# A change to a kernel

A Trainium2 kernel in raw Bass. Each change is traced through the code before it is run; then its result is given, and at the end why.

## The inputs

From the reference program:

~~~python
kernel_name = 'mk_perceiver_d1_seqx_r8_d2a0ea'
~~~

The reference program's inputs, by name, type and shape:

~~~text
x: float32 [128, 32, 128]
ctx_768: float32 [128, 257, 96]
L0_xattn_Wq: float32 [128, 1024]
L0_xattn_Wk: float32 [96, 1024]
L0_xattn_Wv: float32 [96, 1024]
L0_xattn_Wo: float32 [1024, 128]
L0_xattn_bo: float32 [128]
L0_attn_mix_k: float32 [1, 1, 128]
L0_attn_mix_v: float32 [1, 1, 128]
L0_attn_mix_r: float32 [1, 1, 128]
L0_attn_W_key: float32 [128, 128]
L0_attn_W_value: float32 [128, 128]
L0_attn_W_receptance: float32 [128, 128]
L0_attn_W_output: float32 [128, 128]
L0_attn_time_decay: float32 [16]
L0_attn_time_first: float32 [16]
L0_ffn_Wr: float32 [8, 128]
L0_ffn_br: float32 [8]
L0_ffn_W1: float32 [8, 512, 128]
L0_ffn_b1: float32 [8, 512]
L0_ffn_W2: float32 [8, 128, 512]
L0_ffn_b2: float32 [8, 128]
~~~

## The kernel

This version passes the check below. Parts that the changes do not touch are left out, as marked.

~~~python
from contextlib import ExitStack
import concourse.bass as bass
from concourse import mybir
ALU = mybir.AluOpType
ACT = mybir.ActivationFunctionType
# ... lines 6 to 11 stand in the diff
def wait(eng, sem, value):
    if isinstance(value, int) and value <= 0:
        return
    eng.wait_ge(sem, value)
class Chain:
    def __init__(self, eng, sem):
        self.eng, self.sem, self.base, self.count = eng, sem, 0, 0
    def at(self, base):
        self.base, self.count = base, 0
    def link(self, ins):
        self.count += 1
        ins.then_inc(self.sem, 1)
        self.eng.wait_ge(self.sem, self.base + self.count)
    def mark(self, ins):
        self.count += 1
        ins.then_inc(self.sem, 1)
def perceiver_layer_kernel(nc, x, ctx, Wq, Wk, Wv, Wo, bo, mix_k, mix_v, mix_r, W_key, W_value,
                           W_rec, W_out, decay, first, Wr, br, W1, b1, W2, b2, out):
    B, N, C = x.shape
    _, M, CC = ctx.shape
    HD = Wq.shape[1]
    H = 16
    D = HD // H
    SCALE = float(D) ** -0.5
    TOK = B * N
    G = TOK // P
    GB = P // N
# ... lines 39 to 44 left out
    CH = 8
    CT = G // CH
    SEQ = CT * GB
    T = CT * P
    E = Wr.shape[0]
    FF = W1.shape[1]
    FC = FF // P
# ... lines 52 to 57 stand in the diff
    def sem(name):
# ... lines 59 to 65 stand in the diff
        stats = sb("stats", [P, G, 6])
        mean = sb("mean", [P, G])
        std = sb("std", [P, G])
        rst = sb("rst", [P, G])
        tmpv = sb("tmpv", [P, G])
        varp = sb("varp", [P, G])
        xn = sb("xn", [P, 2, CT, C])
# ... lines 73 to 79 left out
        s_out = sem("s_out")
# ... lines 81 to 125 left out
        s_tab = sem("s_tab")
        s_texp = sem("s_texp")
        s_tdve = sem("s_tdve")
        s_ln2 = sem("s_ln2")
# ... lines 130 to 139 stand in the diff
            return arena.enter_context(nc.sbuf_tensor(name, shape, dt))
        x1h = asb("x1h", [P, TOK], F16)
        x1l = asb("x1l", [P, TOK], F16)
        bob = asb("bob", [P, C])
        Ahi = asb("Ahi", [P, H, CC], F16)
        Alo = asb("Alo", [P, H, CC], F16)
        Bhi = asb("Bhi", [CC, H, C], F16)
        Blo = asb("Blo", [CC, H, C], F16)
        raw = asb("raw", [P, NP2, GB, MC + 1, CC])
# ... lines 149 to 175 left out
        wqT = warena.enter_context(nc.sbuf_tensor("wqT", [P, H // 2, P], F32))
        wkT = warena.enter_context(nc.sbuf_tensor("wkT", [P, H // 2, CC], F32))
        wvT = warena.enter_context(nc.sbuf_tensor("wvT", [P, H // 2, CC], F32))
# ... lines 179 to 181 left out
        def lsb(name, shape, dt=F32):
            return late.enter_context(nc.sbuf_tensor(name, shape, dt))
# ... lines 184 to 200 left out
        dmx = lsb("dmx", [P, T])
        ekv = lsb("ekv", [P, T])
        fab = lsb("fab", [P, 2, T])
        cs = lsb("cs", [P, 2, SEQ, N + 1])
        sraw = lsb("sraw", [P, 2, T])
        scl = lsb("scl", [P, 2, T])
        sst = lsb("sst", [P, 2, T])
        num = lsb("num", [P, T])
# ... lines 209 to 238 stand in the diff
            return buf[:, :, :].rearrange("p (q two) c -> p two q c", two=2)[:, k % 2, 4 * (k // 2):4 * (k // 2) + 4, :]
        def where(it, j):
            return 8 * it + j, 2 * it + j // GB, j % GB, (j // GB) % NP2
        def pe_ctxT(n, s8, s4):
# ... lines 243 to 245 left out
            for half, src in enumerate((chi, clo)):
# ... lines 247 to 284 left out
        def pe_y(g, gp):
            wait(nc.tensor, s_Ol, GB * (g + 1))
# ... lines 287 to 298 left out
        def exists(n, last=B):
            return not isinstance(n, int) or 0 <= n < last
# ... lines 301 to 333 left out
        def act_step(it, j):
            n, g, jj, gp = where(it, j)
            if exists(n - 1):
                wait(nc.scalar, s_PV, n - 2)
                for c in range(MC):
                    wait(nc.scalar, s_T, MC * (n - 1) + c + 1)
                    nc.scalar.activation(Th[:, n_par(j - 1), c, :], bank[4 + c][:, :], ACT.Copy).then_inc(s_Th, 1)
            for t in range(QT):
                if exists(n + 1):
# ... lines 343 to 345 left out
                    nc.scalar.activation(Pe[:, n_par(j + 1), t, :], bank[SB[t]][:, 0:M], ACT.Exp,
                                         bias=nmax[:, n_par(j + 1), t:t + 1],
# ... lines 348 to 350 left out
            if exists(n - 1):
# ... lines 352 to 354 left out
                nc.scalar.activation(Oh[:, ((j - 1) // GB) % NP2, :, ((j - 1) % GB) * N:((j - 1) % GB + 1) * N],
                                     bank[6][0:CC, :].rearrange("p (h t) -> p h t", h=H), ACT.Copy).then_inc(s_Oh, 1)
        def q_view(buf, par, c):
            return buf[:, par, :, c * P:(c + 1) * P].rearrange("p b (h t) -> p h b t", h=QT)
        def act_q(k, par, c):
            wait(nc.scalar, s_q, k + 1)
            wait(nc.scalar, s_S, QT * (k - c) - QT * GB)
            nc.scalar.activation(q_view(qh, par, c), bank[3][0:CC, :].rearrange("p (h b t) -> p h b t", h=QT, b=GB),
                                 ACT.Copy).then_inc(s_qh, 1)
        def dve_q(k, par, c):
            wait(nc.vector, s_qh, k + 1)
            nc.vector.tensor_tensor(q_view(ql, par, c), bank[3][0:CC, :].rearrange("p (h b t) -> p h b t", h=QT, b=GB),
                                    q_view(qh, par, c), ALU.subtract).then_inc(s_ql, 1)
        def dve_step(it, j):
# ... lines 369 to 371 left out
            for kind, t in (("max", 0), ("max", 1), ("low", 0), ("max", 2), ("low", 1), ("max", 3)):
                if kind == "low" and exists(n - 1):
                    wait(nc.vector, s_Th, MC * (n - 1) + t + 1)
                    nc.vector.tensor_tensor(Tl[:, n_par(j - 1), t, :], bank[4 + t][:, :], Th[:, n_par(j - 1), t, :],
                                            ALU.subtract).then_inc(s_Tl, 1)
# ... lines 377 to 390 left out
            if exists(n - 1):
                wait(nc.vector, s_Oh, n)
                sl = (slice(None), ((j - 1) // GB) % NP2, slice(None), slice(((j - 1) % GB) * N, ((j - 1) % GB + 1) * N))
                nc.vector.tensor_tensor(Ol[sl], bank[6][0:CC, :].rearrange("p (h t) -> p h t", h=H), Oh[sl],
                                        ALU.subtract).then_inc(s_Ol, 1)
            if jj == 1 and exists(g - 1, G):
                wait(nc.vector, s_y, g)
                tile = X[:, bass.ds(g - 1, 1), :].rearrange("p o c -> p (o c)")
                nc.vector.tensor_tensor(tile, tile, bank[3][:, 0:C], ALU.add).then_inc(s_res, 1)
# ... lines 400 to 411 left out
        def pool_step(it, j):
            n, g, jj, gp = where(it, j)
            if exists(n + 1):
# ... lines 415 to 423 left out
                nc.gpsimd.tensor_tensor(e12[:, par, 0:R3:2, :], lastcol.unsqueeze(1).broadcast_to([P, 2, QT]),
                                        one[:, 0:1].unsqueeze(2).broadcast_to([P, 2, QT]), ALU.mult).then_inc(s_ehi, 1)
                wait(nc.gpsimd, s_ehi, n + 2)
                nc.gpsimd.tensor_tensor(e12[:, par, 1, :], lastcol, e12[:, par, 0, :], ALU.subtract).then_inc(s_elo, 1)
            if exists(n + 4):
                if (j + 4) % GB == 0:
                    wait(nc.gpsimd, s_ctx[((j + 4) // GB) % NP2], 32 * (it + 1 + ((j + 4) // GB - ((j + 4) // GB) % NP2) // NP2))
                pool_prep(n + 4, (j + 4) % NC8, ((j + 4) // GB) % NP2, (j + 4) % GB)
        def pipeline(eng, step):
            for j in range(-1, 7):
                step(0, j)
            with eng.Fori(1, B // 8 - 1) as it:
                for j in range(-1, 7):
                    step(it, j)
            for j in range(-1, 10):
                step(B // 8 - 1, j)
        def over_chunks(eng):
            def run(body):
                body(0)
# ... lines 443 to 448 stand in the diff
            def _(i):
                for t in range(CT):
                    nc.vector.bn_stats(stats[:, bass.ds(CT * i + t, 1), :].rearrange("p o s -> p (o s)"),
                                       X[:, bass.ds(CT * i + t, 1), :].rearrange("p o c -> p (o c)"))\
                        .then_inc(chain.sem, 1)
            chain.at(base + G)
            nc.vector.wait_ge(chain.sem, base + G)
            chain.mark(nc.vector.tensor_tensor(tmpv[:, :], stats[:, :, 1], stats[:, :, 4], ALU.add))
# ... lines 457 to 461 left out
        def dve_rstd(chain, phase):
            nc.vector.tensor_tensor(varp[:, :], varp[:, :], tmpv[:, :], ALU.add).then_inc(s_var, 1)
# ... lines 464 to 485 left out
        def _(sp):
            sp.dma_start(X[:, :, :], xt_dram).then_inc(s_x, 16)
            sp.dma_start(wq_r[:, :], Wq).then_inc(s_w, 16)
            sp.dma_start(wk_r[:, :], Wk).then_inc(s_w, 16)
            sp.dma_start(wv_r[:, :], Wv).then_inc(s_w, 16)
            sp.dma_start(wo_r[:, :, :], Wo.rearrange("(a p) c -> p a c", p=P)).then_inc(s_w, 16)
            sp.dma_start(bob[:, :], bo.rearrange("(o c) -> o c", o=1).broadcast_to([P, C])).then_inc(s_bo, 16)
            sp.dma_start(c256[:, :], ctx[:, LAST, :]).then_inc(s_c256, 16)
            sp.wait_ge(s_raw0, 2)
            def load_ctx(g, par):
                b0 = GB * g
                wait(sp, s_clo, GB * (g - 1))
                sp.dma_start(raw[:, par, :, 0:MC, :], ctx_main[:, bass.ds(b0, GB), :, :]).then_inc(s_ctx[par], 16)
                sp.dma_start(raw[0:1, par, :, MC, :], ctx[bass.ds(b0, GB), LAST:M, :].rearrange("b o c -> o b c"))\
                    .then_inc(s_ctx[par], 16)
            def load_z(g, par):
                wait(sp, s_PV, GB * (g - 1))
                for t in range(QT):
                    sp.dma_start(Z[t:LR:QT, par, :, t, :], zdram[:, bass.ds(GB * g, GB), :]).then_inc(s_z[par], 16)
            load_ctx(0, 0)
            load_ctx(1, 1)
            sp.wait_ge(s_ch, 2)
            for r, part in enumerate((c256h, c256h, c256l)):
                sp.dma_start(zdram[r], part[:, :]).then_inc(s_zd, 16)
            sp.wait_ge(s_zd, 16 * R3)
# ... lines 511 to 516 left out
            sp.wait_ge(s_res, G)
            for i, w in enumerate((W_key, W_value, W_rec, W_out)):
                sp.dma_start(w2r[:, i, :], w).then_inc(s_w2, 16)
            for i, m in enumerate((mix_k, mix_v, mix_r)):
                sp.dma_start(mix[:, i:i + 1], col(m)).then_inc(s_w2, 16)
# ... lines 522 to 541 stand in the diff
            nc.gpsimd.memset(one[:, :], 1.0).then_inc(s_id, 1)
            nc.gpsimd.memset(raw[:, :, :, MC, :], 0.0).then_inc(s_raw0, 1)
            nc.gpsimd.memset(Z[:, :, :, :, :], 0.0).then_inc(s_raw0, 1)
            pool.wait_ge(s_id, 2)
            nc.gpsimd.affine_select(out=identf[:, :], in_=identf[:, :], compare_op=ALU.not_equal, fill=1.0,
                                    base=0, pattern=[[-1, P]], channel_multiplier=1).then_inc(s_const, 1)
            pool.wait_ge(s_const, 1)
            nc.gpsimd.tensor_copy(ident[:, :], identf[:, :]).then_inc(s_const, 1)
# ... lines 550 to 553 left out
            nc.gpsimd.tensor_tensor(c256l[:, :], c256[:, :], c256h[:, :], ALU.subtract).then_inc(s_ch, 1)
# ... lines 555 to 558 left out
            pool.wait_ge(s_xn1, CH)
            nc.gpsimd.tensor_tensor(X[:, :, :], X[:, :, :], bob[:, :].unsqueeze(1).broadcast_to([P, G, C]), ALU.add)\
                .then_inc(s_bo, 1)
            pipeline(nc.gpsimd, pool_step)
            pool.wait_ge(s_res, G)
            nc.gpsimd.iota(tt[:, :], pattern=[[1, N + 1]], base=0, channel_multiplier=0,
                           allow_small_or_imprecise_dtypes=True).then_inc(s_tab, 1)
            nc.gpsimd.iota(desc[:, :], pattern=[[-1, E]], base=E, channel_multiplier=0,
# ... lines 567 to 582 stand in the diff
                pool.wait_ge(s_m["xc"], i + 1)
                for k in range(3):
                    last = nc.gpsimd.tensor_tensor(tmp3[:, k, :].rearrange("p (s n) -> p s n", n=N), xT33[:, :, 0:N],
                                                   omm[:, k:k + 1].unsqueeze(2).broadcast_to([P, SEQ, N]), ALU.mult)
                last.then_inc(s_m["tmp"], 1)
                for k in range(2):
                    pool.wait_ge(s_m["cs"], 2 * i + k + 1)
# ... lines 590 to 595 stand in the diff
            for k in range(6):
                act.wait_ge(s_wT, k + 1)
                dst, w = ((wqT, P), (wkT, CC), (wvT, CC))[k // 2]
                nc.scalar.activation(dst[:, 4 * (k % 2):4 * (k % 2) + 4, :],
                                     bank[k % 2][:, 0:4 * w].rearrange("p (a c) -> p a c", a=4), ACT.Copy)\
                    .then_inc(s_wTc, 1)
            for k in range(8):
# ... lines 603 to 607 left out
                else:
                    nc.scalar.activation(heads(Bhi, k - 4),
                                         bank[2 + k % 2][0:CC, :].rearrange("p (a c) -> p a c", a=4), ACT.Copy)\
                        .then_inc(s_abh, 1)
            @over_chunks(act)
            def _(i):
                act.wait_ge(s_x1T, i + 1)
                nc.scalar.activation(x1h[:, bass.ds(T * i, T)], bank[4][:, :], ACT.Copy).then_inc(s_x1h, 1)
            for c in range(QT):
# ... lines 617 to 622 stand in the diff
            nc.scalar.activation(nlw[:, :], dcy[:, :], ACT.Exp).then_inc(s_texp, 1)
            act.wait_ge(s_tdve, 1)
            act.wait_ge(s_tab, 1)
            nc.scalar.activation(apw[:, :], tt[:, :], ACT.Exp, scale=nlw2[:, 0:1])\
                .then_inc(s_texp, 1)
            @over_chunks(act)
            def _(i):
                act.wait_ge(s_m["xT"], i + 1)
                wait(act, s_m["mix"], i)
                nc.scalar.activation(xT33[:, :, 1:N + 1], bank[0][:, :].rearrange("p (s n) -> p s n", n=N), ACT.Copy)\
                    .then_inc(s_m["xc"], 1)
                act.wait_ge(s_m["kvr"], 3 * i + 1)
                wait(act, s_m["res"], i)
# ... lines 636 to 664 stand in the diff
            pe.wait_ge(s_w, 16 * 4)
            for k in range(6):
                src, w = ((wq_r, P), (wk_r, CC), (wv_r, CC))[k // 2]
                wait(pe, s_wTc, k - 1)
                for a in range(4):
                    p = 4 * (k % 2) + a
                    last = nc.tensor.transpose(bank[k % 2][:, a * w:(a + 1) * w], src[:, p * P:(p + 1) * P],
                                               identf[0:w, 0:w])
                last.then_inc(s_wT, 1)
            pe.wait_ge(s_wTc, 6)
            for k in range(8):
                wait(pe, s_abl, k - 1)
                for a in range(4):
                    lo, pair = (k % 2) * D, (k % 4) // 2 * 4 + a
# ... lines 679 to 690 left out
            pe.wait_ge(s_x1l, CH)
            pe.wait_ge(s_abl, 8)
            pe_ctxT(0, 0, 0)
            for c in range(QT):
                pe_q(c, c, slice(0, P))
            pe.wait_ge(s_ql, QT)
            pipeline(nc.tensor, pe_step)
            pe.wait_ge(s_res, G)
            pe.wait_ge(s_w2, 16 * (7 + 2 * HS))
# ... lines 700 to 707 stand in the diff
                pe_norm_T(0, 0, s_m["xT"])
                for k in range(3):
                    pe.wait_ge(s_m["mix"], i + 1)
                    nc.tensor.matmul(bank[1 + k][:, :], w2T[:, k, :], xm3[:, k, :], start=True, stop=True)\
                        .then_inc(s_m["kvr"], 1)
                pe.wait_ge(s_m["ek"], i + 1)
                nc.tensor.matmul(bank[4][:, :], blk[:, :], ek[:, :], start=True, stop=True).then_inc(s_m["sum"], 1)
                pe.wait_ge(s_m["o"], i + 1)
                for t in range(CT):
# ... lines 717 to 765 stand in the diff
            dve.wait_ge(s_x, 16)
            dve_stats(chain, 0)
            dve_rstd(chain, 1)
            for k in range(8):
                dve.wait_ge(s_abh, k + 1)
                if k < 4:
                    nc.vector.scalar_tensor_tensor(heads(Alo, k), bank[2 + k % 2][:, 0:4 * CC].rearrange("p (a c) -> p a c", a=4),
                                                   SCALE, heads(Ahi, k), ALU.mult, ALU.subtract).then_inc(s_abl, 1)
                else:
                    nc.vector.tensor_tensor(heads(Blo, k - 4), bank[2 + k % 2][0:CC, :].rearrange("p (a c) -> p a c", a=4),
                                            heads(Bhi, k - 4), ALU.subtract).then_inc(s_abl, 1)
            @over_chunks(dve)
            def _(i):
# ... lines 779 to 781 left out
                nc.vector.tensor_tensor(x1l[:, bass.ds(T * i, T)], bank[4][:, :], x1h[:, bass.ds(T * i, T)],
                                        ALU.subtract).then_inc(s_x1l, 1)
# ... lines 784 to 788 left out
            dve.wait_ge(s_res, G)
            base = LS
            dve_stats(chain, base)
            dve_rstd(chain, 2)
            dve.wait_ge(s_w2, 16 * (7 + 2 * HS))
            chain.link(nc.vector.tensor_scalar(omm[:, :], mix[:, :], -1.0, 1.0, ALU.mult, ALU.add))
            dve.wait_ge(s_texp, 1)
# ... lines 796 to 802 stand in the diff
            def _(i):
                m.at(per * i)
                dve_norm(i, 0, s_m["xn"])
                dve.wait_ge(s_m["tmp"], i + 1)
                for k in range(3):
                    last = nc.vector.scalar_tensor_tensor(xm3[:, k, :].rearrange("p (s n) -> p s n", n=N),
# ... lines 809 to 811 left out
                last.then_inc(s_m["mix"], 1)
                v3 = lambda a: a.rearrange("p (s n) -> p s n", n=N)
                inv = iap[:, 1:N + 1].unsqueeze(1).broadcast_to([P, SEQ, N])
                dve.wait_ge(s_m["ek"], i + 1)
                dve.wait_ge(s_m["kvr"], 3 * i + 2)
                m.link(nc.vector.tensor_tensor(ekv[:, :], ek[:, :], bank[2][:, :], ALU.mult))
                m.mark(nc.vector.tensor_tensor(v3(fab[:, 0, :]), v3(ekv[:, :]), inv, ALU.mult))
                dve.wait_ge(s_m["sum"], i + 1)
                m.link(nc.vector.tensor_tensor(v3(fab[:, 1, :]), v3(bank[4][:, :]), inv, ALU.mult))
                wait(dve, s_m["st"], 2 * i)
                for k in range(2):
# ... lines 823 to 825 left out
                    last.then_inc(s_m["cs"], 1)
                for k in range(2):
                    dve.wait_ge(s_m["st"], 2 * i + k + 1)
                    m.link(nc.vector.tensor_scalar(scl[:, k, :], sraw[:, k, :], -FMAX, FMAX, ALU.max, ALU.min))
                    m.link(nc.vector.scalar_tensor_tensor(sst[:, k, :], sraw[:, k, :], FMAX, scl[:, k, :],
                                                          ALU.is_le, ALU.mult))
                m.mark(nc.vector.scalar_tensor_tensor(num[:, :], ekv[:, :], nlw[:, 1:2], sst[:, 0, :], ALU.mult, ALU.add))
                m.link(nc.vector.scalar_tensor_tensor(den[:, :], bank[4][:, :], nlw[:, 1:2], sst[:, 1, :],
                                                      ALU.mult, ALU.add))
                m.link(nc.vector.tensor_scalar(dmx[:, :], den[:, :], 1e-6, None, ALU.max))
                dve.wait_ge(s_m["er"], i + 1)
                m.link(nc.vector.scalar_tensor_tensor(rec[:, :], er[:, :], 1.0, dmx[:, :], ALU.add, ALU.mult))
                m.link(nc.vector.reciprocal(den[:, :], rec[:, :]))
# ... lines 839 to 876 stand in the diff
        'L0_ffn_Wr', 'L0_ffn_br', 'L0_ffn_W1', 'L0_ffn_b1', 'L0_ffn_W2', 'L0_ffn_b2']
_OUTS = [((128, 32, 128), 'float32')]
def kernel(**inputs):
    import numpy as _np
# ... lines 881 to 895 left out
~~~

## The check

Each version is built for the chip and then run in the instruction-level simulator with its race detector on. The run must end, and the outputs must be finite and agree with the reference within bounds. A version can fail by a data race, a semaphore race, a deadlock, NaN or inf, wrong values, a read of memory that it has not written, or a refusal by the build. The simulator fills memory that was never written with NaN and refuses most reads of bytes that still belong to an earlier tile.

## Change 1, to the kernel above

~~~diff
--- before.py
+++ after.py
@@ -6,6 +6,8 @@
 AX = mybir.AxisListType
 F32 = mybir.dt.float32
 F16 = mybir.dt.float16
+I32 = mybir.dt.int32
+U32 = mybir.dt.uint32
 P = 128
 EPS = 1e-5
 FMAX = 3.4028234663852886e38
@@ -52,6 +54,10 @@
     HS = C // H
     R3 = 3
     LR = R3 * QT
+    RW = C + 3
+    NT = G + E
+    UN = 4
+    FAR = 1 << 20
     top = ExitStack()
     def sb(name, shape, dt=F32):
         return top.enter_context(nc.sbuf_tensor(name, shape, dt))
@@ -59,7 +65,8 @@
         return top.enter_context(nc.semaphore(name))
     with top:
         bank = [top.enter_context(nc.psum_tensor(f"bank{i}", [P, 512], F32)) for i in range(8)]
-        X = sb("X", [P, G, C])
+        R = sb("R", [P, G, RW])
+        X = R[:, :, 0:C]
         identf = sb("identf", [P, P])
         one = sb("one", [P, 1])
         ident = sb("ident", [P, P], F16)
@@ -130,10 +137,26 @@
         s_m = {n: sem("m_" + n) for n in ("xn", "xT", "xc", "tmp", "mix", "kvr", "ek", "er", "er1", "sum",
                                           "cs", "st", "o", "y", "res", "ch")}
         s_w3 = sem("s_w3")
-        s_w3e = [sem(f"s_w3e{i}") for i in range(2)]
+        s_w3r = sem("s_w3r")
         s_w3T = sem("s_w3T")
-        s_w3Tc = sem("s_w3Tc")
-        s_f = {n: sem("f_" + n) for n in ("xn", "xT", "xc", "lg", "h", "hr", "y", "acc", "ch", "eq")}
+        s_w3h = sem("s_w3h")
+        s_w3l = sem("s_w3l")
+        s_small = sem("s_small")
+        s_smallT = sem("s_smallT")
+        s_ftab = sem("s_ftab")
+        s_fill = sem("s_fill")
+        s_row = sem("s_row")
+        s_hot = sem("s_hot")
+        s_cnt = sem("s_cnt")
+        s_pos = sem("s_pos")
+        s_te = sem("s_te")
+        s_sorted = sem("s_sorted")
+        s_route = sem("s_route")
+        s_ysum = sem("s_ysum")
+        s_f = {n: sem("f_" + n) for n in ("xn", "xT", "xc", "lg", "rt")}
+        s_xs = [sem(f"s_xs{u}") for u in range(4)]
+        s_store = [sem(f"s_store{u}") for u in range(4)]
+        s_t = {n: sem("t_" + n) for n in ("xn", "xT", "xh", "xl", "h", "hr", "hh", "hl", "y", "sum", "out")}
         block = top.enter_context(nc.Block())
         arena = ExitStack()
         def asb(name, shape, dt=F32):
@@ -209,30 +232,61 @@
         den = lsb("den", [P, T])
         rec = lsb("rec", [P, T])
         oT = lsb("oT", [P, T])
-        w1r = lsb("w1r", [P, 2, FC, C])
-        w2fr = lsb("w2fr", [P, 2, FF])
-        W1T = lsb("W1T", [P, E, FF])
-        W2T = lsb("W2T", [P, E, FC, C])
+        w1r = lsb("w1r", [P, FC, C])
+        w2fr = lsb("w2fr", [P, FF])
+        W1h = lsb("W1h", [P, E, FF], F16)
+        W1l = lsb("W1l", [P, E, FF], F16)
+        W2h = lsb("W2h", [P, E, FF], F16)
+        W2l = lsb("W2l", [P, E, FF], F16)
         wrr = lsb("wrr", [E, C])
         wrT = lsb("wrT", [P, E])
         brb = lsb("brb", [P, E])
         b1r = lsb("b1r", [E * FC, P])
         b1T = lsb("b1T", [P, E * FC])
-        b2r = lsb("b2r", [1, E * C])
-        ones1 = lsb("ones1", [1, P])
+        b2b = lsb("b2b", [P, E, C])
         desc = lsb("desc", [P, E])
+        tri = lsb("tri", [P, P], F16)
+        onesh = lsb("onesh", [P, P], F16)
+        onesr = lsb("onesr", [P, G])
+        kk = lsb("kk", [P, E, G])
+        ti = lsb("ti", [P, NT, E])
+        fill = lsb("fill", [P, RW])
         x3T = lsb("x3T", [P, T])
-        lg = lsb("lg", [P, CT, E])
-        eq = lsb("eq", [P, CT, E])
-        wt = lsb("wt", [P, CT, E])
-        mx = lsb("mx", [P, CT])
-        hb = lsb("hb", [P, 2, FC, T])
+        lg = lsb("lg", [P, G, E])
+        eq = lsb("eq", [P, G, E])
+        wt = lsb("wt", [P, G, E])
+        hot = lsb("hot", [P, G, E], F16)
+        mx = lsb("mx", [P, G])
+        cnt = lsb("cnt", [P, G, E])
+        run = lsb("run", [P, G, E])
+        before = lsb("before", [P, G, E])
+        slot = lsb("slot", [P, G, E])
+        gt = lsb("gt", [P, E, G])
+        tiles = lsb("tiles", [P, E])
+        ends = lsb("ends", [P, E])
+        offs = lsb("offs", [P, E])
+        ge = lsb("ge", [P, NT, E])
+        te = lsb("te", [P, NT])
+        tei = lsb("tei", [P, NT], I32)
+        posf = lsb("posf", [P, G])
+        pos = lsb("pos", [P, G], U32)
+        xs = lsb("xs", [P, UN, RW])
+        xsn = lsb("xsn", [P, 2, C])
+        xsh = lsb("xsh", [P, 2, P], F16)
+        xsl = lsb("xsl", [P, 2, P], F16)
+        hr = lsb("hr", [P, 2, FC, P])
+        hh = lsb("hh", [P, 2, FC, P], F16)
+        hl = lsb("hl", [P, 2, FC, P], F16)
+        ysum = lsb("ysum", [P, 2, C])
+        yout = lsb("yout", [P, UN, C])
+        idx = lsb("idx", [P, UN], U32)
         late.close()
         bankh = [b[:, :].bitcast(F16) for b in bank]
         zdram = nc.dram_tensor("last_rows", [R3, B, CC], F16, kind="Internal").ap()
         SB = (0, 1, 2, 0)
         xt_dram = x.rearrange("(g b) n c -> (b n) g c", b=GB)
-        out_dram = out.rearrange("(g b) n c -> (b n) g c", b=GB)
+        out_rows = out.rearrange("b n c -> (b n) c")
+        sorted_rows = nc.dram_tensor("sorted_rows", [NT * P, RW], F32, kind="Internal").ap()
         ctx_main = ctx[:, 0:MC * P, :].rearrange("b (p s) c -> p b s c", s=MC)
         col = lambda a: a.rearrange("a b c -> c (a b)")
         def heads(buf, k):
@@ -443,6 +497,14 @@
                 with eng.Fori(1, CH) as i:
                     body(i)
             return run
+        def over_tiles(eng, step):
+            for u in range(-1, 2 * UN - 1):
+                step(0, u)
+            with eng.Fori(2, NT // UN) as it:
+                for u in range(-1, UN - 1):
+                    step(it, u)
+            for u in (UN - 1, UN):
+                step(NT // UN - 1, u)
         LS = G + 6 + 5
         def dve_stats(chain, base):
             @over_chunks(nc.vector)
@@ -522,20 +584,29 @@
             for i, v in enumerate((decay, first)):
                 for a in range(HS):
                     sp.dma_start(dcy[a:P:HS, i:i + 1], v.rearrange("(h o) -> h o", o=1)).then_inc(s_w2, 16)
-            sp.dma_start(wrr[:, :], Wr).then_inc(s_w3, 16)
+            sp.dma_start(wrr[:, :], Wr).then_inc(s_small, 16)
+            sp.dma_start(b1r[:, :], b1.rearrange("e (f p) -> (e f) p", p=P)).then_inc(s_small, 16)
             sp.dma_start(brb[:, :], br.rearrange("(o e) -> o e", o=1).broadcast_to([P, E])).then_inc(s_w3, 16)
-            sp.dma_start(b1r[:, :], b1.rearrange("e (f p) -> (e f) p", p=P)).then_inc(s_w3, 16)
-            sp.dma_start(b2r[:, :], b2.rearrange("(o e) d -> o (e d)", o=1)).then_inc(s_w3, 16)
-            for e in range(E):
-                if e >= 2:
-                    sp.wait_ge(s_w3T, 1 + 2 * (e - 1))
-                sp.dma_start(w1r[:, e % 2, :, :], W1[e].rearrange("(f p) d -> p f d", p=P)).then_inc(s_w3e[e % 2], 16)
-                sp.dma_start(w2fr[:, e % 2, :], W2[e]).then_inc(s_w3e[e % 2], 16)
+            sp.dma_start(b2b[:, :, :], b2.rearrange("(o e) d -> o e d", o=1).broadcast_to([P, E, C])).then_inc(s_w3, 16)
+            sp.wait_ge(s_ftab, 7)
+            sp.dma_start(sorted_rows.rearrange("(t p) c -> p t c", p=P),
+                         fill[:, :].unsqueeze(1).broadcast_to([P, NT, RW])).then_inc(s_fill, 16)
             @over_chunks(sp)
             def _(i):
-                sp.wait_ge(s_f["acc"], E * (i + 1))
-                sp.dma_start(out_dram[:, bass.ds(CT * i, CT), :], X[:, bass.ds(CT * i, CT), :]).then_inc(s_out, 16)
-            sp.wait_ge(s_out, 16 * CH)
+                wait(sp, s_w3T, 2 * i)
+                sp.dma_start(w1r[:, :, :], W1[bass.ds(i, 1)].rearrange("e (f p) d -> p (e f) d", p=P)).then_inc(s_w3r, 16)
+                sp.dma_start(w2fr[:, :], W2[bass.ds(i, 1)].rearrange("e d f -> d (e f)")).then_inc(s_w3r, 16)
+            sp.wait_ge(s_sorted, 16 * G)
+            def load_tile(s, u):
+                wait(sp, s_t["sum"], s - UN + 1)
+                sp.dma_start(xs[:, u, :], sorted_rows[bass.ds(P * s, P), :]).then_inc(s_xs[u], 16)
+            for u in range(UN):
+                load_tile(u, u)
+            with sp.Fori(1, NT // UN) as i:
+                for u in range(UN):
+                    load_tile(UN * i + u, u)
+            for u in range(UN):
+                sp.wait_ge(s_store[u], 16 * (NT // UN))
         @block.gpsimd
         def _(pool):
             nc.gpsimd.memset(identf[:, :], 0.0).then_inc(s_id, 1)
@@ -567,16 +638,30 @@
                            allow_small_or_imprecise_dtypes=True).then_inc(s_tab, 1)
             nc.gpsimd.memset(xT33[:, :, :], 0.0).then_inc(s_tab, 1)
             nc.gpsimd.memset(cs[:, :, :, :], 0.0).then_inc(s_tab, 1)
-            nc.gpsimd.memset(ones1[:, :], 1.0).then_inc(s_tab, 1)
             nc.gpsimd.memset(onesn[:, :], 1.0).then_inc(s_tab, 1)
             nc.gpsimd.memset(blk[:, :], 1.0).then_inc(s_tab, 1)
-            pool.wait_ge(s_tab, 7)
+            pool.wait_ge(s_tab, 6)
             bv = blk[:, :].rearrange("p (h a) -> p h a", a=HS)
             nc.gpsimd.affine_select(out=bv, in_=bv, compare_op=ALU.is_ge, fill=0.0, base=0,
                                     pattern=[[-HS, H], [0, HS]], channel_multiplier=1).then_inc(s_tab, 1)
-            pool.wait_ge(s_tab, 8)
+            pool.wait_ge(s_tab, 7)
             nc.gpsimd.affine_select(out=bv, in_=bv, compare_op=ALU.is_ge, fill=0.0, base=HS - 1,
                                     pattern=[[HS, H], [0, HS]], channel_multiplier=-1).then_inc(s_tab, 1)
+            nc.gpsimd.memset(tri[:, :], 1.0).then_inc(s_ftab, 1)
+            nc.gpsimd.memset(onesh[:, :], 1.0).then_inc(s_ftab, 1)
+            nc.gpsimd.memset(onesr[:, :], 1.0).then_inc(s_ftab, 1)
+            nc.gpsimd.memset(fill[:, 0:RW - 1], 0.0).then_inc(s_ftab, 1)
+            nc.gpsimd.iota(kk[:, :, :], pattern=[[0, E], [P, G]], base=0, channel_multiplier=0,
+                           allow_small_or_imprecise_dtypes=True).then_inc(s_ftab, 1)
+            nc.gpsimd.iota(ti[:, :, :], pattern=[[1, NT], [0, E]], base=0, channel_multiplier=0,
+                           allow_small_or_imprecise_dtypes=True).then_inc(s_ftab, 1)
+            nc.gpsimd.iota(fill[:, RW - 1:RW], pattern=[[1, 1]], base=FAR, channel_multiplier=1,
+                           allow_small_or_imprecise_dtypes=True).then_inc(s_ftab, 1)
+            nc.gpsimd.iota(R[:, :, RW - 1], pattern=[[P, G]], base=0, channel_multiplier=1,
+                           allow_small_or_imprecise_dtypes=True).then_inc(s_ftab, 1)
+            pool.wait_ge(s_ftab, 8)
+            nc.gpsimd.affine_select(out=tri[:, :], in_=tri[:, :], compare_op=ALU.is_gt, fill=0.0, base=0,
+                                    pattern=[[1, P]], channel_multiplier=-1).then_inc(s_ftab, 1)
             @over_chunks(nc.gpsimd)
             def _(i):
                 pool.wait_ge(s_tdve, 1)
@@ -590,6 +675,27 @@
                     nc.gpsimd.tensor_tensor(sraw[:, k, :].rearrange("p (s n) -> p s n", n=N), cs[:, k, :, 0:N],
                                             apw[:, 0:N].unsqueeze(1).broadcast_to([P, SEQ, N]), ALU.mult)\
                         .then_inc(s_m["st"], 1)
+            pool.wait_ge(s_fill, 16)
+            pool.wait_ge(s_row, 2)
+            pool.wait_ge(s_pos, 1)
+            for g in range(G):
+                nc.gpsimd.indirect_dma_start(sorted_rows, bass.IndirectOffsetOnAxis(ap=pos[:, g:g + 1], axis=0),
+                                             R[:, g, :], None, bounds_check=NT * P - 1).then_inc(s_sorted, 16)
+            def pool_tile(it, u):
+                s = UN * it + u
+                if exists(s, NT):
+                    wait(pool, s_t["hh"], s + 1)
+                    wait(pool, s_t["y"], s - 1)
+                    nc.gpsimd.tensor_tensor(hl[:, u % 2, :, :], hr[:, u % 2, :, :], hh[:, u % 2, :, :], ALU.subtract)\
+                        .then_inc(s_t["hl"], 1)
+                if exists(s - 1, NT):
+                    pass
+                    pool.wait_ge(s_sorted, 16 * G)
+                    v = (u - 1) % UN
+                    nc.gpsimd.indirect_dma_start(out_rows, bass.IndirectOffsetOnAxis(ap=idx[:, v:v + 1], axis=0),
+                                                 yout[:, v, :], None, bounds_check=TOK - 1, oob_is_err=False)\
+                        .then_inc(s_store[v], 16)
+            over_tiles(pool, pool_tile)
         @block.scalar
         def _(act):
             act_std(1)
@@ -617,6 +723,9 @@
                 act_q(c, 0, c)
             pipeline(nc.scalar, act_step)
             act_std(2)
+            act.wait_ge(s_smallT, 1)
+            nc.scalar.activation(wrT[:, :], bank[0][:, 0:E], ACT.Copy).then_inc(s_smallT, 1)
+            nc.scalar.activation(b1T[:, :], bank[0][:, E:E + E * FC], ACT.Copy).then_inc(s_smallT, 1)
             act.wait_ge(s_w2T, 1)
             nc.scalar.activation(w2T[:, :, :].rearrange("p a c -> p (a c)"), bank[1][:, :], ACT.Copy).then_inc(s_w2Tc, 1)
             act.wait_ge(s_w2, 16 * (7 + 2 * HS))
@@ -636,29 +745,34 @@
                 nc.scalar.activation(ek[:, :], bank[1][:, :], ACT.Exp).then_inc(s_m["ek"], 1)
                 act.wait_ge(s_m["kvr"], 3 * i + 3)
                 nc.scalar.activation(er[:, :], bank[3][:, :], ACT.Exp, scale=-1.0).then_inc(s_m["er"], 1)
+                for k, dst in enumerate((W1h, W2h)):
+                    act.wait_ge(s_w3T, 2 * i + k + 1)
+                    nc.scalar.activation(dst[:, bass.ds(i, 1), :].rearrange("p o f -> p (o f)"), bank[6 + k][:, :],
+                                         ACT.Copy).then_inc(s_w3h, 1)
             act_std(3)
-            act.wait_ge(s_w3T, 1)
-            nc.scalar.activation(wrT[:, :], bank[0][:, 0:E], ACT.Copy).then_inc(s_w3Tc, 1)
-            nc.scalar.activation(b1T[:, :], bank[0][:, E:E + E * FC], ACT.Copy).then_inc(s_w3Tc, 1)
-            for e in range(E):
-                act.wait_ge(s_w3T, 2 + 2 * e)
-                nc.scalar.activation(W1T[:, e, :], bank[1][:, :], ACT.Copy).then_inc(s_w3Tc, 1)
-                act.wait_ge(s_w3T, 3 + 2 * e)
-                nc.scalar.activation(W2T[:, e, :, :].rearrange("p f c -> p (f c)"), bank[2][:, :], ACT.Copy)\
-                    .then_inc(s_w3Tc, 1)
-            act.wait_ge(s_w3Tc, 2 + 2 * E)
             @over_chunks(act)
             def _(i):
                 act.wait_ge(s_f["xT"], i + 1)
-                wait(act, s_f["y"], E * i)
+                wait(act, s_f["rt"], i)
                 nc.scalar.activation(x3T[:, :], bank[0][:, :], ACT.Copy).then_inc(s_f["xc"], 1)
-                for e in range(E):
-                    if e >= 2:
-                        act.wait_ge(s_f["y"], E * i + e - 1)
+            act.wait_ge(s_te, 1)
+            act.wait_ge(s_f["lg"], CH)
+            def act_tile(it, u):
+                s = UN * it + u
+                if exists(s, NT):
+                    e = act.value_load(tei[0:1, bass.ds(s, 1)], min_val=0, max_val=E - 1)
+                    wait(act, s_t["h"], s + 1)
+                    wait(act, s_t["hl"], s - 1)
+                    act.wait_ge(s_smallT, 3)
                     for f in range(FC):
-                        act.wait_ge(s_f["h"], E * FC * i + FC * e + f + 1)
-                        nc.scalar.activation(hb[:, e % 2, f, :], bank[2 + f][:, :], ACT.Relu,
-                                             bias=b1T[:, FC * e + f:FC * e + f + 1]).then_inc(s_f["hr"], 1)
+                        last = nc.scalar.activation(hr[:, u % 2, f, :], bank[2 + u % 2][:, f * P:(f + 1) * P], ACT.Relu,
+                                                    bias=b1T[:, bass.ds(FC * e + f, 1)])
+                    last.then_inc(s_t["hr"], 1)
+                if exists(s + 1, NT):
+                    wait(act, s_t["xT"], s + 2)
+                    wait(act, s_t["h"], s)
+                    nc.scalar.activation(xsh[:, (u + 1) % 2, :], bank[(u + 1) % 2][:, 0:P], ACT.Copy).then_inc(s_t["xh"], 1)
+            over_tiles(act, act_tile)
         @block.tensor
         def _(pe):
             pe.wait_ge(s_const, 2)
@@ -700,8 +814,12 @@
             for a in range(4):
                 last = nc.tensor.transpose(bank[1][:, a * P:(a + 1) * P], w2r[:, a, :], identf[:, :])
             last.then_inc(s_w2T, 1)
+            pe.wait_ge(s_small, 32)
+            nc.tensor.transpose(bank[0][:, 0:E], wrr[:, :], identf[0:E, 0:E])
+            nc.tensor.transpose(bank[0][:, E:E + E * FC], b1r[:, :], identf[0:E * FC, 0:E * FC]).then_inc(s_smallT, 1)
             pe.wait_ge(s_w2Tc, 1)
-            pe.wait_ge(s_tab, 9)
+            pe.wait_ge(s_smallT, 3)
+            pe.wait_ge(s_tab, 8)
             @over_chunks(pe)
             def _(i):
                 pe.wait_ge(s_m["xn"], i + 1)
@@ -717,49 +835,63 @@
                     last = nc.tensor.matmul(bank[5][:, t * P:(t + 1) * P], oT[:, t * P:(t + 1) * P], w2T[:, 3, :],
                                             start=True, stop=True)
                 last.then_inc(s_m["y"], 1)
-            pe.wait_ge(s_w3, 16 * 4)
-            pe.wait_ge(s_m["res"], CH)
-            nc.tensor.transpose(bank[0][:, 0:E], wrr[:, :], identf[0:E, 0:E])
-            nc.tensor.transpose(bank[0][:, E:E + E * FC], b1r[:, :], identf[0:E * FC, 0:E * FC]).then_inc(s_w3T, 1)
-            for e in range(E):
-                pe.wait_ge(s_w3e[e % 2], 32 * (e // 2 + 1))
-                wait(pe, s_w3Tc, 2 + 2 * e if e else 0)
+                pe.wait_ge(s_w3r, 32 * (i + 1))
+                wait(pe, s_w3l, 2 * i)
                 for f in range(FC):
-                    last = nc.tensor.transpose(bank[1][:, f * P:(f + 1) * P], w1r[:, e % 2, f, :], identf[:, :])
+                    last = nc.tensor.transpose(bank[6][:, f * P:(f + 1) * P],
+                                               w1r[:, f, :], identf[:, :])
                 last.then_inc(s_w3T, 1)
                 for f in range(FC):
-                    last = nc.tensor.transpose(bank[2][:, f * P:(f + 1) * P], w2fr[:, e % 2, f * P:(f + 1) * P],
+                    last = nc.tensor.transpose(bank[7][:, f * P:(f + 1) * P],
+                                               w2fr[:, f * P:(f + 1) * P],
                                                identf[:, :])
                 last.then_inc(s_w3T, 1)
-            pe.wait_ge(s_w3Tc, 2 + 2 * E)
             @over_chunks(pe)
             def _(i):
                 pe.wait_ge(s_f["xn"], i + 1)
                 pe_norm_T(0, 0, s_f["xT"])
                 pe.wait_ge(s_f["xc"], i + 1)
+                wait(pe, s_f["lg"], i)
                 for t in range(CT):
                     last = nc.tensor.matmul(bank[1][:, t * E:(t + 1) * E], x3T[:, t * P:(t + 1) * P], wrT[:, :],
                                             start=True, stop=True)
-                last.then_inc(s_f["lg"], 1)
-                for e in range(E + 1):
-                    if e < E:
-                        for f in range(FC):
-                            if e:
-                                pe.wait_ge(s_f["hr"], E * FC * i + FC * (e - 1) + f + 1)
-                            nc.tensor.matmul(bank[2 + f][:, :], W1T[:, e, f * P:(f + 1) * P], x3T[:, :],
-                                             start=True, stop=True).then_inc(s_f["h"], 1)
-                    if e:
-                        y = e - 1
-                        pe.wait_ge(s_f["hr"], E * FC * i + FC * e)
-                        if y >= 2:
-                            pe.wait_ge(s_f["acc"], E * i + y - 1)
-                        for t in range(CT):
-                            o = bank[6 + y % 2][:, t * P:(t + 1) * P]
-                            for f in range(FC):
-                                nc.tensor.matmul(o, hb[:, y % 2, f, t * P:(t + 1) * P], W2T[:, y, f, :],
-                                                 start=(f == 0), stop=False)
-                            last = nc.tensor.matmul(o, ones1[:, :], b2r[:, y * C:(y + 1) * C], start=False, stop=True)
-                        last.then_inc(s_f["y"], 1)
+                last.then_inc(s_f["rt"], 1)
+            pe.wait_ge(s_hot, 1)
+            for k, m in enumerate((tri, onesh)):
+                nc.tensor.matmul(bank[2 + k][:, 0:G * E], m[:, :], hot[:, :, :].rearrange("p g e -> p (g e)"),
+                                 start=True, stop=True).then_inc(s_cnt, 1)
+            pe.wait_ge(s_te, 1)
+            def pe_tile(it, u):
+                s = UN * it + u
+                if exists(s, NT):
+                    e = pe.value_load(tei[0:1, bass.ds(s, 1)], min_val=0, max_val=E - 1)
+                    wait(pe, s_t["xl"], s + 1)
+                    wait(pe, s_t["hr"], s - 1)
+                    pe.wait_ge(s_w3l, 2 * E)
+                    for f in range(FC):
+                        for k, (w, a) in enumerate(((W1h, xsh), (W1h, xsl), (W1l, xsh))):
+                            last = nc.tensor.matmul(bank[2 + u % 2][:, f * P:(f + 1) * P],
+                                                    w[:, bass.ds(e, 1), f * P:(f + 1) * P].rearrange("p o c -> p (o c)"),
+                                                    a[:, u % 2, :], start=(k == 0), stop=(k == 2))
+                    last.then_inc(s_t["h"], 1)
+                if exists(s + 1, NT):
+                    v = (u + 1) % 2
+                    wait(pe, s_t["xn"], s + 2)
+                    wait(pe, s_t["xl"], s)
+                    nc.tensor.transpose(bank[v][:, 0:P], xsn[:, v, :], identf[:, :]).then_inc(s_t["xT"], 1)
+                if exists(s - 1, NT):
+                    v = (u - 1) % 2
+                    e = pe.value_load(tei[0:1, bass.ds(s - 1, 1)], min_val=0, max_val=E - 1)
+                    wait(pe, s_t["hl"], s)
+                    wait(pe, s_t["sum"], s - 2)
+                    pe.wait_ge(s_w3l, 2 * E)
+                    for f in range(FC):
+                        for k, (a, w) in enumerate(((hh, W2h), (hh, W2l), (hl, W2h))):
+                            last = nc.tensor.matmul(bank[4 + v][:, 0:C], a[:, v, f, :],
+                                                    w[:, bass.ds(e, 1), f * P:(f + 1) * P].rearrange("p o c -> p (o c)"),
+                                                    start=(f == 0 and k == 0), stop=(f == FC - 1 and k == 2))
+                    last.then_inc(s_t["y"], 1)
+            over_tiles(pe, pe_tile)
         @block.vector
         def _(dve):
             chain = Chain(dve, s_ln)
@@ -796,7 +928,7 @@
             nc.vector.tensor_scalar(nlw2[:, :], nlw[:, :], -1.0, None, ALU.mult).then_inc(s_tdve, 1)
             dve.wait_ge(s_texp, 2)
             chain.link(nc.vector.reciprocal(iap[:, :], apw[:, :]))
-            dve.wait_ge(s_tab, 9)
+            dve.wait_ge(s_tab, 8)
             m = Chain(dve, s_m["ch"])
             per = 12
             @over_chunks(dve)
@@ -839,38 +971,95 @@
                 nc.vector.tensor_tensor(oT[:, :], num[:, :], den[:, :], ALU.mult).then_inc(s_m["o"], 1)
                 assert m.count == per
                 dve.wait_ge(s_m["y"], i + 1)
-                xc = X[:, bass.ds(CT * i, CT), :].rearrange("p t c -> p (t c)")
-                nc.vector.tensor_tensor(xc, xc, bank[5][:, :], ALU.add).then_inc(s_m["res"], 1)
+                xc = X[:, bass.ds(CT * i, CT), :]
+                nc.vector.tensor_tensor(xc, xc, bank[5][:, :].rearrange("p (t c) -> p t c", t=CT), ALU.add)\
+                    .then_inc(s_m["res"], 1)
+                for k, (hi, lo) in enumerate(((W1h, W1l), (W2h, W2l))):
+                    dve.wait_ge(s_w3h, 2 * i + k + 1)
+                    e = (slice(None), bass.ds(i, 1), slice(None))
+                    nc.vector.tensor_tensor(lo[e].rearrange("p o f -> p (o f)"), bank[6 + k][:, :],
+                                            hi[e].rearrange("p o f -> p (o f)"), ALU.subtract).then_inc(s_w3l, 1)
             dve.wait_ge(s_m["res"], CH)
             dve_stats(chain, base + LS + 2)
             dve_rstd(chain, 3)
-            dve.wait_ge(s_w3, 16 * 4)
-            f = Chain(dve, s_f["ch"])
-            per3 = 5
+            nc.vector.tensor_copy(R[:, :, C], mean[:, :]).then_inc(s_row, 1)
+            nc.vector.tensor_copy(R[:, :, C + 1], rst[:, :]).then_inc(s_row, 1)
+            dve.wait_ge(s_w3, 32)
             @over_chunks(dve)
             def _(i):
-                f.at(per3 * i)
+                wait(dve, s_f["xT"], i)
                 dve_norm(i, 0, s_f["xn"])
-                dve.wait_ge(s_f["lg"], i + 1)
-                f.link(nc.vector.tensor_tensor(lg[:, :, :], bank[1][:, 0:CT * E].rearrange("p (t e) -> p t e", e=E),
-                                               brb[:, :].unsqueeze(1).broadcast_to([P, CT, E]), ALU.add))
-                f.link(nc.vector.tensor_reduce(mx[:, :], lg[:, :, :], AX.X, ALU.max))
-                f.link(nc.vector.tensor_tensor(eq[:, :, :], lg[:, :, :], mx[:, :].unsqueeze(2).broadcast_to([P, CT, E]),
-                                               ALU.is_equal))
-                f.link(nc.vector.tensor_tensor(wt[:, :, :], eq[:, :, :], desc[:, :].unsqueeze(1).broadcast_to([P, CT, E]),
-                                               ALU.mult))
-                f.link(nc.vector.tensor_reduce(mx[:, :], wt[:, :, :], AX.X, ALU.max))
-                nc.vector.tensor_tensor(eq[:, :, :], wt[:, :, :], mx[:, :].unsqueeze(2).broadcast_to([P, CT, E]),
-                                        ALU.is_equal).then_inc(s_f["eq"], 1)
-                dve.wait_ge(s_f["eq"], i + 1)
-                for e in range(E):
-                    dve.wait_ge(s_f["y"], E * i + e + 1)
-                    wait(dve, s_f["acc"], E * i + e)
-                    for t in range(CT):
-                        xc = X[:, bass.ds(CT * i + t, 1), :].rearrange("p o c -> p (o c)")
-                        last = nc.vector.scalar_tensor_tensor(xc, bank[6 + e % 2][:, t * P:(t + 1) * P],
-                                                              eq[:, t, e:e + 1], xc, ALU.mult, ALU.add)
-                    last.then_inc(s_f["acc"], 1)
+                dve.wait_ge(s_f["rt"], i + 1)
+                nc.vector.tensor_tensor(lg[:, bass.ds(CT * i, CT), :],
+                                        bank[1][:, 0:CT * E].rearrange("p (t e) -> p t e", e=E),
+                                        brb[:, :].unsqueeze(1).broadcast_to([P, CT, E]), ALU.add)\
+                    .then_inc(s_f["lg"], 1)
+            dve.wait_ge(s_f["lg"], CH)
+            r = Chain(dve, s_route)
+            r.link(nc.vector.tensor_reduce(mx[:, :], lg[:, :, :], AX.X, ALU.max))
+            r.link(nc.vector.tensor_tensor(eq[:, :, :], lg[:, :, :], mx[:, :].unsqueeze(2).broadcast_to([P, G, E]),
+                                           ALU.is_equal))
+            r.link(nc.vector.tensor_tensor(wt[:, :, :], eq[:, :, :], desc[:, :].unsqueeze(1).broadcast_to([P, G, E]),
+                                           ALU.mult))
+            r.link(nc.vector.tensor_reduce(mx[:, :], wt[:, :, :], AX.X, ALU.max))
+            nc.vector.tensor_tensor(hot[:, :, :], wt[:, :, :], mx[:, :].unsqueeze(2).broadcast_to([P, G, E]),
+                                    ALU.is_equal).then_inc(s_hot, 1)
+            dve.wait_ge(s_cnt, 2)
+            r.link(nc.vector.tensor_copy(cnt[:, :, :].rearrange("p g e -> p (g e)"), bank[3][:, 0:G * E]))
+            for e in range(E):
+                r.mark(nc.vector.tensor_tensor_scan(run[:, :, e], onesr[:, :], cnt[:, :, e], 0.0, ALU.mult, ALU.add))
+            dve.wait_ge(s_route, r.count)
+            r.mark(nc.vector.tensor_tensor(before[:, :, :], run[:, :, :], cnt[:, :, :], ALU.subtract))
+            r.link(nc.vector.tensor_tensor(gt[:, :, :], run[:, G - 1, :].unsqueeze(2).broadcast_to([P, E, G]), kk[:, :, :],
+                                           ALU.is_gt))
+            r.link(nc.vector.tensor_reduce(tiles[:, :], gt[:, :, :], AX.X, ALU.add))
+            r.link(nc.vector.tensor_tensor_scan(ends[:, :], onesr[:, 0:E], tiles[:, :], 0.0, ALU.mult, ALU.add))
+            r.mark(nc.vector.tensor_tensor(ge[:, :, :], ti[:, :, :], ends[:, :].unsqueeze(1).broadcast_to([P, NT, E]),
+                                           ALU.is_ge))
+            r.link(nc.vector.tensor_tensor(offs[:, :], ends[:, :], tiles[:, :], ALU.subtract))
+            r.link(nc.vector.scalar_tensor_tensor(before[:, :, :], offs[:, :].unsqueeze(1).broadcast_to([P, G, E]), float(P),
+                                                  before[:, :, :], ALU.mult, ALU.add))
+            r.link(nc.vector.tensor_tensor(slot[:, :, :], bank[2][:, 0:G * E].rearrange("p (g e) -> p g e", e=E),
+                                           before[:, :, :], ALU.add))
+            r.link(nc.vector.tensor_tensor(slot[:, :, :], slot[:, :, :], hot[:, :, :], ALU.mult))
+            r.link(nc.vector.tensor_reduce(posf[:, :], slot[:, :, :], AX.X, ALU.add))
+            nc.vector.tensor_copy(pos[:, :], posf[:, :]).then_inc(s_pos, 1)
+            r.link(nc.vector.tensor_reduce(te[:, :], ge[:, :, :], AX.X, ALU.add))
+            nc.vector.tensor_scalar(tei[:, :], te[:, :], float(E - 1), None, ALU.min).then_inc(s_te, 1)
+            dve.wait_ge(s_te, 1)
+            def dve_tile(it, u):
+                s = UN * it + u
+                if exists(s + 1, NT):
+                    v, w = (u + 1) % 2, (u + 1) % UN
+                    wait(dve, s_xs[w], 16 * (it + 1 + (u + 1) // UN))
+                    wait(dve, s_t["xT"], s)
+                    nc.vector.tensor_scalar(xsn[:, v, :], xs[:, w, 0:C], xs[:, w, C:C + 1], xs[:, w, C + 1:C + 2],
+                                            ALU.subtract, ALU.mult).then_inc(s_t["xn"], 1)
+                if exists(s, NT):
+                    v = u % 2
+                    wait(dve, s_t["hr"], s + 1)
+                    wait(dve, s_t["y"], s - 1)
+                    nc.vector.tensor_copy(hh[:, v, :, :], hr[:, v, :, :]).then_inc(s_t["hh"], 1)
+                if exists(s + 1, NT):
+                    v = (u + 1) % 2
+                    wait(dve, s_t["xh"], s + 2)
+                    wait(dve, s_t["h"], s)
+                    nc.vector.tensor_tensor(xsl[:, v, :], bank[v][:, 0:P], xsh[:, v, :], ALU.subtract)\
+                        .then_inc(s_t["xl"], 1)
+                if exists(s - 1, NT):
+                    v, w = (u - 1) % 2, (u - 1) % UN
+                    wait(dve, s_t["y"], s)
+                    wait(dve, s_t["out"], s - 2)
+                    nc.vector.tensor_tensor(ysum[:, v, :], bank[4 + v][:, 0:C], xs[:, w, 0:C], ALU.add)\
+                        .then_inc(s_ysum, 1)
+                    e = dve.value_load(tei[0:1, bass.ds(s - 1, 1)], min_val=0, max_val=E - 1)
+                    wait(dve, s_store[w], 16 * (it + (u - 1) // UN))
+                    nc.vector.tensor_copy(idx[:, w:w + 1], xs[:, w, RW - 1:RW]).then_inc(s_t["sum"], 1)
+                    wait(dve, s_ysum, s)
+                    nc.vector.tensor_tensor(yout[:, w, :], ysum[:, v, :],
+                                            b2b[:, bass.ds(e, 1), :].rearrange("p o c -> p (o c)"), ALU.add)\
+                        .then_inc(s_t["out"], 1)
+            over_tiles(dve, dve_tile)
 _INS = ['x', 'ctx_768', 'L0_xattn_Wq', 'L0_xattn_Wk', 'L0_xattn_Wv', 'L0_xattn_Wo', 'L0_xattn_bo',
         'L0_attn_mix_k', 'L0_attn_mix_v', 'L0_attn_mix_r', 'L0_attn_W_key', 'L0_attn_W_value',
         'L0_attn_W_receptance', 'L0_attn_W_output', 'L0_attn_time_decay', 'L0_attn_time_first',
~~~

### Trace

1. Hunks in order.
- Names: I32, U32, RW=C+3, NT=G+E, UN=4, FAR.
- X becomes a view of R `[P, G, RW]`. New semaphores include `s_t`, `s_xs`, `s_store`, `s_route`, `s_ysum`.
- Late buffers: fp16 hi/lo weights, routing tables, `xs`, `hr/hh/hl`, `ysum`, `yout`, `idx`. DRAM gains `sorted_rows`.
- `over_tiles` is added.
- SP: small loads, fill of `sorted_rows`, weight loads per chunk, tile loads; the out store is gone.
- Pool: tables, scatter to `sorted_rows`, `pool_tile` with scatter to `out_rows`.
- ACT: `wrT`/`b1T` early, weight hi copies from banks 6 and 7, `act_tile`.
- PE: weight transposes in banks 6 and 7, counts in banks 2 and 3, `pe_tile` in banks 0 to 5.
- DVE: weight lo parts, routing arithmetic, `dve_tile`.

2. Loop shape. x is [128, 32, 128], so TOK=4096, G=32, GB=4. The chunk loop loads `W1[bass.ds(i, 1)]` for CH=8 trips and later waits use `2 * E`, which fits E=8. NT=40 and NT//UN=10. `over_tiles` runs s=-1..6, then it=2..9 with u=-1..2 (s=7..38), then s=39 and 40. Every s from -1 to 40 occurs once, so tiles 0 to 39 each meet all stages.

3. Space. The old fp32 W1T and W2T held 32 KiB; four fp16 arrays hold 32 KiB. `w1r`/`w2fr` halve (8 KiB saved) and `hb` (16 KiB) goes. The additions (b2b 4 KiB, about 9 arrays of 1 KiB, tile buffers around 16 KiB) are of the same size, so growth is small.

4. Weight path. Does the single `w1r` get overwritten too soon? SP waits `s_w3T >= 2*i`, the count after both transposes of chunk i-1. PE waits `s_w3r >= 32*(i+1)` and `s_w3l >= 2*i`, so banks 6 and 7 have been read by DVE, which itself waited `s_w3h`. For i=0, 3 and 7 the values are 0/32, 6/128 and 14/256. These agree.

5. Small transposes. PE writes bank 0 and raises `s_smallT` to 1; ACT waits 1 and raises it to 3; PE waits 3 before the chunk loop reuses bank 0. Table counts: one memset is removed, so 9 becomes 8, with inner waits 6 and 7; the two iotas and four memsets give 6.

6. Tables. PE reads `tri` and `onesh` after `s_hot` only. Is Pool's work covered? DVE reaches `s_hot` after `dve.wait_ge(s_m["tmp"], i + 1)`, and Pool issues `tmp3` after `pool.wait_ge(s_ftab, 8)` and after the select on `tri`. Each Q7 core does its share of one Pool instruction before the next, so the later completion by all cores includes the select. The same chain covers `kk`, `ti` and `onesr` for DVE.

7. Routing. The link/mark counts: five `run` scans (E=8) are marked and then `dve.wait_ge(s_route, r.count)` closes them; `before` is marked and the next link waits for a count that includes it; `ge` is marked and covered by the link on `offs`. `slot` reads bank 2 after `s_cnt >= 2`. PE rewrites bank 2 only after `s_te`, raised after `slot`. (The scans number eight, one per e; the earlier figure of five is corrected, with the same wait closing them.)

8. Sort scatter. Pool waits `s_fill` 16, `s_row` 2 and `s_pos` 1; 32 scatters add 16 each, and SP waits `16 * G` = 512, the full total, before `load_tile`. No partial count is used.

9. Tile input side. DVE for tile s+1 waits `s_xs[w]` at `16 * (it + 1 + (u + 1)//UN)`: tile 0 gives 16, tile 4 (it=0, u=3) gives 32, tile 39 (it=9, u=2) gives 160. SP reloads slot s%4 after `s_t["sum"] >= s-3`, raised by the `idx` copy of tile s-4, the last reader of that slot. `xsn` waits `xT >= s`, `xsh` waits `h >= s`, and bank v is rewritten after `xl >= s`. All are two tiles back, the depth of the buffers.

10. Tile middle. `hr` waits `hl >= s-1`; `hh` waits `hr >= s+1` and `y >= s-1`; `hl` waits `hh >= s+1` and `y >= s-1`; bank 4+v waits `sum >= s-2`, which follows `ysum` of tile s-3 on DVE. At step s=3, y(2) goes to bank 4, last read for tile 0, and `sum >= 1` covers it.

11. Tile output. DVE writes `idx[:, w:w + 1]` raising `s_t["sum"]`, then `yout[:, w, :]` raising `s_t["out"]`. Before that it waits `s_store[w]` at `16 * (it + (u - 1)//UN)`, which protects the slot from a store still reading. What orders the opposite direction? Pool's branch reads
`if exists(s - 1, NT): pass; pool.wait_ge(s_sorted, 16 * G)`
and then scatters `yout[:, v, :]` with offsets `idx[:, v:v + 1]`. `s_sorted` reached 512 before any tile began and says nothing about tile s-1.

12. Can another Pool wait stand in? In step s=1, Pool waits `hh >= 2` and `y >= 0`. DVE's order in that step is xsn(2), hh(1), xsl(2), ysum(0), idx(0), yout(0). The value `hh = 2` comes from hh(1), ahead of idx(0) and yout(0). So Pool may issue hl(1) and the scatter of tile 0 while DVE has not written slot 0. `hl` has no dependency on `out` either. In the middle, s=10: `hh >= 11` comes before yout(9), with `y >= 9` meaning only y(8). In the last step, s=40, `exists(s, NT)` is false, so Pool waits on nothing fresh and scatters tile 39 straight after tile 38's scatter.

13. Does any engine read `s_t["out"]` for Pool? The only wait on it is DVE's own `wait(dve, s_t["out"], s - 2)`. The scatter's reads of `yout` and `idx` are therefore unordered with the DVE writes, for every tile.

14. Which symptom comes first? `hl(1)` covers 512 elements with two inputs, about 1.1 µs at 2.6 cycles each, and software DMA adds about 1 µs. DVE meanwhile needs a few short instructions, and y(0) can run under hr(1). The writes may thus land before the read in time, giving sound values, yet without an ordering edge. If the read comes first, slot 0 is unwritten. In either order the two accesses are concurrent. Tile 39's scatter has the least cover.

15. Weighing. Steps 2 to 10 show consistent counts. The one fault is the missing wait on the finished `yout`/`idx` before Pool's scatter, present on every schedule as an unordered pair. An unwritten read or wrong values depends on timing and ranks below. The forecast is a data race on `yout`/`idx` between DVE and the Pool-issued DMA.

Verdict before the run: it fails with a data race (chance of passing: 3 in 100).

### Result

The version failed with a data race.

~~~text
RaceCondition: Single-core race (core 0)
WRITE(idx) without proper synchronization with prior op READ(idx) that updates s_store0 to 16, but this WRITE only waited on s_store0 >= 0.
Prior Instruction I-771 :  PL DMACopy out=[dt.float32@out_0_dram_set:[[128, 4096], [1, 128]]] in=[dt.float32@yout_set:[[512, 128], [1, 128]], dt.uint32@idx_set:[[4, 128], [1, 1]], R[Pool_val_4095_769]] queue=qPoolDynamic mode=Copy oob_is_err=False cce_op=AluOpType.bypass single_packet=False ant_dge_precooked=False  update:S[s_store0]+=16
Current Instruction I-7563 : DVE TensorCopy out=[dt.uint32@idx_set:[[4, 128], [1, 1]]] in=[dt.float32@xs_set+130:[[524, 128], [1, 1]]]  update:S[t_sum]++1
~~~

## Trying a fix

Steps 11 to 13 found it. READ(idx) is Pool's scatter of tile 0, I-771, raising `s_store0` to 16; I-7563 is DVE's first `idx` write, whose wait of 0 is rightly empty. Pool needs `s_t["out"]` at s, which also covers the earlier `idx` copy.

~~~diff
--- before.py
+++ after.py
@@ -690,5 +690,5 @@
                         .then_inc(s_t["hl"], 1)
                 if exists(s - 1, NT):
-                    pass
+                    wait(pool, s_t["out"], s)
                     pool.wait_ge(s_sorted, 16 * G)
                     v = (u - 1) % UN
~~~

Tile s-1 raises `s_t["out"]` to s, after its `idx` copy on the same engine, so the scatter reads finished data in both buffers. The existing `s_store[w]` waits then guard reuse. No cycle arises: DVE's output of tile s-1 needs y(s-1), which needs hl(s-1), issued one Pool step earlier. The remaining risks are a detector that wants `idx` covered by `s_t["sum"]` itself, or a fault hidden until now; both look small. Chance of passing: 91 in 100.

The patched version passed the check.

The run confirms that one wait on `s_t["out"]` clears the race and hides no second fault in this check; the patched version was not run on a chip. It cures the fault, since the scatter now follows both of its tile's writes. It does not hold back Pool's next `hl`, that of tile s+1: this one already waits for `hh` of tile s+1, which DVE issues after `yout` of tile s-1. The printed code shows no other place to mend.

## Why change 1 failed

A DMA issued by one engine from data that another engine writes needs a semaphore wait on the issuing side; program order on either engine supplies none. The rule comes from the Trainium skill's architecture overview, and its DMA page adds that such waits happen on the issuing sequencer. Before the change, SP stored `X` only after `sp.wait_ge(s_f["acc"], E * (i + 1))`. A chip could scatter stale or unwritten rows and offsets (not run).

The trace in hindsight. The forecast was right, by the real cause. Steps 11 and 12 decided it, and both hold.

Step 3 is false where it says "`w1r`/`w2fr` halve (8 KiB saved)". Each went from 4 KiB to 2 KiB per partition, so 4 KiB is saved. The verdict does not rest on it.

Step 14 left open which access comes first. In this run the read of slot 0 came before tile 0's write. The trace named no second fault, and the patched version passed without another repair.

To carry over. When an engine issues a DMA from buffers that another engine fills, check that a wait on the issuing engine, direct or through a chain of waits, comes after the last write of that same tile's data and offsets. A buffer-reuse wait in the other direction, here zero on the first trip, does not order the read after the write.
